# A change to a kernel

A Trainium2 kernel in raw Bass. Each change is traced through the code before it is run; then its result is given, and at the end why.

## The inputs

From the reference program:

~~~python
kernel_name = 'mk_macaron_d2_jaxref_r8_8a33c1'
~~~

The reference program's inputs, by name, type and shape:

~~~text
L0_attn_x: float32 [4, 512, 128]
L0_attn_in_proj_w: float32 [512, 128]
L0_attn_conv_w: float32 [256, 1, 4]
L0_attn_conv_b: float32 [256]
L0_attn_x_proj_w: float32 [33, 256]
L0_attn_dt_proj_w: float32 [256, 1]
L0_attn_dt_proj_b: float32 [256]
L0_attn_A_log: float32 [256, 16]
L0_attn_D: float32 [256]
L0_attn_out_proj_w: float32 [128, 256]
L0_ffn_w1_w: float32 [512, 128]
L0_ffn_w1_s: float32 [512]
L0_ffn_w2_w: float32 [512, 128]
L0_ffn_w2_s: float32 [512]
L0_ffn_h1_w: float32 [512, 512]
L0_ffn_h1_s: float32 [512]
L0_ffn_h2_w: float32 [512, 512]
L0_ffn_h2_s: float32 [512]
L0_ffn_w3_w: float32 [128, 512]
L0_ffn_w3_s: float32 [128]
L1_attn_Wq: float32 [128, 1024]
L1_attn_bq: float32 [1024]
L1_attn_Wkv: float32 [128, 256]
L1_attn_bkv: float32 [256]
L1_attn_Wo: float32 [1024, 128]
L1_ffn_gate_w: float32 [64, 128]
L1_ffn_gate_bias: float32 [64]
L1_ffn_Wg: float32 [64, 88, 128]
L1_ffn_Wu: float32 [64, 88, 128]
L1_ffn_Wd: float32 [64, 128, 88]
L1_ffn_Sg: float32 [176, 128]
L1_ffn_Su: float32 [176, 128]
L1_ffn_Sd: float32 [128, 176]
~~~

## The kernel

This version passes the check below. Parts that the changes do not touch are left out, as marked.

~~~python
from contextlib import ExitStack
import numpy as np
import concourse.bass as bass
from concourse import mybir
P = 128
T = 512
NB = 4
NT = T * NB
HID = 512
# ... lines 10 to 15 stand in the diff
CH = E * I // P
PAIRS = CH // 2
NTT = NT // P
# ... lines 19 to 27 left out
C_CONV, C_CB, C_DTW, C_DTB, C_D = 17, 25, 27, 29, 31
C_ALOG, C_BQ, C_BK, C_EPS = 33, 65, 73, 74
NCOL = 75
R_GB, R_BV, NROW = 0, 64, 192
K_ID, K_MASK, K_PE, K_TIE, K_ID64, K_ID32, NCONST = 0, 128, 256, 768, 832, 896, 928
W_G, W_U, W_H1, W_H2, W_3, NW = 0, 512, 1024, 3072, 5120, 5632
M_IN, M_X, M_OUT, NM = 0, 512, 578, 834
A_Q, A_K, A_V, A_O, NA = 0, 1024, 1152, 1280, 2304
S_R, S_G, S_U, NS = 0, 64, 240, 416
def program(nc, d):
    ctx = ExitStack()
    with ctx:
# ... lines 40 to 46 left out
        xn_lo = sb("xn_lo", [P, NT], F32R)
        ln_c = sb("ln_c", [P, NT])
        ln_t = sb("ln_t", [P, NT])
        cols = sb("cols", [P, NCOL])
        rows = sb("rows", [P, NROW])
        const = sb("const", [P, NCONST])
# ... lines 53 to 56 left out
        neg_a = sb("neg_a", [P, MC * DS])
        with ExitStack() as layer:
# ... lines 59 to 67 left out
            with ExitStack() as s:
                fb = keeper(s)
                m_raw = fb("m_raw", [P, NM])
                mh, ml = fb("mh", [P, NM], F32R), fb("ml", [P, NM], F32R)
# ... lines 72 to 78 stand in the diff
                dt = fb("dt", [P, 2, MC, T])
                du = fb("du", [P, 2, MC, T])
                g_hi = fb("g_hi", [P, MC, T], F32R)
                g_lo = fb("g_lo", [P, MC, T], F32R)
# ... lines 83 to 89 stand in the diff
                m_hc = ln_c[:, :].rearrange("p (k t) -> p k t", k=4)
                m_da = ln_t[:, :].rearrange("p (k t) -> p k t", k=4)
        with ExitStack() as layer:
# ... lines 93 to 132 left out
        ps = ctx.enter_context(nc.psum_tensor("ps", [P, 8, T], F32))
        ident = const[:, K_ID:K_ID + P]
# ... lines 135 to 162 left out
        F1, F2 = group("ffn", {"gate": 4 * NB, "up": 4 * NB, "silu": 4 * NB, "hidden": 4 * NB, "mid": 8 * NB, "gelu": 8 * NB,
                               "hid_hi": 12 * NB, "hid_lo": 12 * NB, "out": NB, "x_new": NB}, 2)
# ... lines 165 to 167 left out
        E1A, E1B, E2A, E2B = group("moe", {"wg_hi": CH, "wg_lo": CH, "wd_hi": CH, "wd_lo": CH, "x_new": 2}
                                   | {f"raw_in{c}": 16 * (CH // 4) for c in range(4)} | {f"rw_in{c}": 48 * (CH // 4) for c in range(4)}
                                   | dict.fromkeys("gate up silu gated weighted h_hi h_lo down".split(), TILES), 4)
# ... lines 171 to 177 stand in the diff
        block = ctx.enter_context(nc.Block())
        def end_phase(eng):
            eng.drain().then_inc(phase_end, 1)
        def start_phase(eng, k):
            eng.wait_ge(phase_end, 4 * k)
        def cut(b):
            return slice(b * T, (b + 1) * T)
        def mm3(pe, out, w_hi, w_lo, x_hi, x_lo, start, stop):
            pe.matmul(out, w_hi, x_hi, start=start, stop=False, skip_group_check=True)
            pe.matmul(out, w_hi, x_lo, start=False, stop=False, skip_group_check=True)
            return pe.matmul(out, w_lo, x_hi, start=False, stop=stop, skip_group_check=True)
        def split_hi(act, hi, full):
            return act.activation(hi, full, ACT.Identity)
        def split_lo(eng, lo, full, hi):
            return eng.tensor_tensor(lo, full, hi.bitcast(F32), ALU.subtract)
        def spin(pe, bank, n):
            for _ in range(n):
                pe.matmul(ps[:, bank, 0:P], mean_w[:, :], mean_w[:, :], start=True, stop=True, skip_group_check=True)
# ... lines 196 to 205 left out
        def ln_pe(pe, L, between=lambda b: None, arrive=lambda b: None):
            def mean(b):
                arrive(b)
                pe.matmul(ps[:, b, :], mean_w[:, :], x[:, cut(b)], start=True, stop=True).then_inc(L["mean"], 1)
# ... lines 210 to 231 left out
        def banks_free(pe, L):
            pe.wait_ge(*L("centred", NB))
            pe.wait_ge(*L("normed", NB))
        def ln_dve(dve, L, between=lambda step: None):
            def centre(b):
                dve.wait_ge(*L("mean", b + 1))
                dve.tensor_tensor(ln_c[:, cut(b)], x[:, cut(b)], ps[:, b, :], ALU.subtract).then_inc(L["centred"], 1)
# ... lines 239 to 244 left out
                dve.tensor_tensor(ln_c[:, cut(b)], ln_c[:, cut(b)], ps[:, 4 + b, :], ALU.mult).then_inc(L["normed"], 1)
# ... lines 246 to 261 left out
        def ln_act(act, L, between=lambda step: None):
# ... lines 263 to 292 left out
        def one_mean(pe, L, b, bank=MEAN_BANK):
            pe.matmul(ps[:, bank, :], mean_w[:, :], x[:, cut(b)], start=True, stop=True).then_inc(L["mean"], 1)
        def one_var(pe, L, b, bank=VAR_BANK):
# ... lines 296 to 300 left out
        def one_spread(pe, L, b, bank=SPREAD_BANK):
            spread_rstd(pe, L, b, bank)
        def one_centre(dve, L, b, bank=MEAN_BANK):
            dve.wait_ge(*L("mean", b + 1))
            dve.tensor_tensor(ln_c[:, cut(b)], x[:, cut(b)], ps[:, bank, :], ALU.subtract).then_inc(L["centred"], 1)
# ... lines 306 to 309 left out
        def one_normalise(dve, L, b, bank=SPREAD_BANK):
            dve.wait_ge(*L("spread", b + 1))
            dve.tensor_tensor(ln_c[:, cut(b)], ln_c[:, cut(b)], ps[:, bank, :], ALU.mult).then_inc(L["normed"], 1)
# ... lines 313 to 315 left out
        def one_deviation(act, L, b, bank=VAR_BANK):
# ... lines 317 to 360 left out
        def route_find(dve, b, k):
            one = [v.unsqueeze(2) for v in r_k]
            total = r_k[3][:, 0:4]
# ... lines 364 to 530 left out
        def weights_low(eng, k, part, parts):
            n = (FFN_CUTS[k + 1] - FFN_CUTS[k]) // parts
            w = slice(FFN_CUTS[k] + part * n, FFN_CUTS[k] + (part + 1) * n)
            split_lo(eng, wl[:, w], w_raw[:, w], wh[:, w]).then_inc(w_lo[k], 1)
# ... lines 535 to 538 left out
        def ffn_dve(dve, S, N, R, L):
            def split(i, layer_, o):
                q = 4 * layer_ + o
                dve.tensor_copy(hid_hi[:, layer_, o, :], f_h[:, o, :]).then_inc(S["hid_hi"], 1)
                dve.wait_ge(*S("hid_hi", 12 * i + q + 1))
                split_lo(dve, hid_lo[:, layer_, o, :], f_h[:, o, :], hid_hi[:, layer_, o, :]).then_inc(S["hid_lo"], 1)
            def block_(i):
                for o in range(HC):
                    dve.wait_ge(*S("up", 4 * i + o + 1))
                    dve.wait_ge(*S("silu", 4 * i + o + 1))
                    dve.scalar_tensor_tensor(f_h[:, o, :], ps[:, 4 + o, :], cols[:, C_W2 + o:C_W2 + o + 1], f_s[:, o, :],
                                             ALU.mult, ALU.mult).then_inc(S["hidden"], 1)
# ... lines 551 to 573 left out
                dve.scalar_tensor_tensor(x[:, cut(i)], ps[:, 3, :], w3_half[:, :], x[:, cut(i)], ALU.mult, ALU.add).then_inc(S["x_new"], 1)
            for i in range(NB):
                block_(i)
        def ffn_pool(pool, N, R, L, between=lambda b: None):
            if R:
                one_low(pool, L, LAST)
                moe_pool(pool, R)
# ... lines 581 to 601 stand in the diff
            pe.matmul(ps[:, FREE_BANK, :], mean_w[:, :], x[:, cut(b)], start=True, stop=True).then_inc(L["mean"], 1)
        def early_vars(pe, L):
            for b in range(NB - 1):
                pe.wait_ge(*L("squared", b + 1))
                for t in range(4):
                    last = pe.matmul(ps[:, FREE_BANK, 4 * b + t:4 * b + t + 1], normed_early(b)[1][:, t * P:(t + 1) * P], mean_w[:, 0:1],
                                     start=True, stop=True, skip_group_check=True)
                last.then_inc(L["var"], 1)
        def early_spread(pe, L, b):
            spread_rstd(pe, L, b, FREE_BANK)
        def early_centre(dve, L, b):
            dve.wait_ge(*L("mean", b + 1))
            dve.tensor_tensor(normed_early(b)[0], x[:, cut(b)], ps[:, FREE_BANK, :], ALU.subtract).then_inc(L["centred"], 1)
        def early_inverse(dve, L, b):
            r = rstd[:, 4 * b:4 * b + 4]
            dve.wait_ge(*L("dev", b + 1))
            dve.reciprocal(r, r).then_inc(L["inv"], 1)
        def early_normalise(dve, L, b):
            dve.wait_ge(*L("spread", b + 1))
            dve.tensor_tensor(normed_early(b)[0], normed_early(b)[0], ps[:, FREE_BANK, :], ALU.mult).then_inc(L["normed"], 1)
        def early_square(act, L, b):
            act.wait_ge(*L("centred", b + 1))
            act.activation(normed_early(b)[1], normed_early(b)[0], ACT.Square).then_inc(L["squared"], 1)
        def early_deviation(act, L, b):
            act.wait_ge(*L("var", NB - 1))
            act.activation(rstd[:, 4 * b:4 * b + 4], ps[:, FREE_BANK, 4 * b:4 * b + 4], ACT.Sqrt, bias=cols[:, C_EPS:C_EPS + 1]).then_inc(L["dev"], 1)
        def early_high(act, L, b):
            act.wait_ge(*L("normed", b + 1))
            split_hi(act, xn_hi[:, cut(b)], normed_early(b)[0]).then_inc(L["xn_hi"], 1)
        def early_low(pool, L, b):
            pool.wait_ge(*L("xn_hi", b + 1))
            split_lo(pool, xn_lo[:, cut(b)], normed_early(b)[0], xn_hi[:, cut(b)]).then_inc(L["xn_lo"], 1)
        def mix_pe(pe, L, N):
            def taps(i, m, bank, odd):
# ... lines 636 to 643 left out
            def z_proj(i, m, bank):
                w = slice(M_IN + (MC + m) * P, M_IN + (MC + m + 1) * P)
                mm3(pe, ps[:, bank, :], mh[:, w], ml[:, w], xn_hi[:, cut(i)], xn_lo[:, cut(i)], True, True).then_inc(M["zproj"], 1)
            def bc_proj(i, bank):
                pe.wait_ge(*M("xs_lo", 2 * i + 2))
                for m in range(MC):
                    w = slice(M_X + 33 * m + 1, M_X + 33 * m + 33)
                    last = mm3(pe, ps[0:2 * DS, bank, :], mh[:, w], ml[:, w], xs_hi[:, m, :], xs_lo[:, m, :], m == 0, m == MC - 1)
                last.then_inc(M["bcproj"], 1)
            def dt_proj(i, bank):
                for m in range(MC):
                    last = mm3(pe, ps[:, bank, :], dtw_hi[:, m, :], dtw_lo[:, m, :], xs_hi[:, m, :], xs_lo[:, m, :], m == 0, m == MC - 1)
                last.then_inc(M["dtproj"], 1)
# ... lines 657 to 665 left out
            z_proj(0, 0, 5)
            z_proj(0, 1, 4)
            pe.wait_ge(*M("conv", 1))
            taps(1, 0, 0, False)
            taps(1, 0, 1, True)
            bc_proj(0, 6)
            pe.wait_ge(*M("dt_w", 2))
            pe.wait_ge(*L("normed", NB))
# ... lines 674 to 787 stand in the diff
            def x_raw(i, m, bank):
                act.wait_ge(*M("x_even", 2 * i + m + 1))
                after(act, "ylin", 2 * (i - 2))
                act.activation(xc[:, i % 3, m, :], ps[:, bank, :], ACT.Identity, bias=conv_bias(m)).then_inc(M["xc_raw"], 1)
            def z_raw(i, m, bank):
                act.wait_ge(*M("zproj", 2 * i + m + 1))
                after(act, "gated", 2 * (i - 2))
                act.activation(sz[:, i % 3, m, :], ps[:, bank, :], ACT.Identity).then_inc(M["sz_raw"], 1)
            def x_silu(i):
                for m in range(MC):
# ... lines 798 to 804 stand in the diff
                act.wait_ge(*M("xc", 2 * i + 2))
                after(act, "dtproj", i)
                act.activation(xs_hi[:, :, :], xc[:, i % 3, :, :], ACT.Identity).then_inc(M["xs_hi"], 1)
# ... lines 808 to 813 stand in the diff
                for m in range(MC):
                    act.activation(dt[:, i % 2, m, :], ps[:, bank, :], ACT.Identity, scale=cols[:, C_DTW + m:C_DTW + m + 1],
# ... lines 816 to 822 stand in the diff
                act.activation(du[:, i % 2, :, :], du[:, i % 2, :, :], ACT.Exp, scale=-1.0).then_inc(M["e"], 1)
            def softplus_ln(i):
                act.wait_ge(*M("e", i + 1))
                act.activation(du[:, i % 2, :, :], du[:, i % 2, :, :], ACT.Ln, bias=1.0).then_inc(M["ln"], 1)
            load_table(act, ACT.Silu)
            x_raw(0, 0, 0)
# ... lines 829 to 841 stand in the diff
            softplus_exp(0)
# ... lines 843 to 901 stand in the diff
            for half, (src, dst) in enumerate(((mh, dtw_hi), (ml, dtw_lo))):
                v = src[:, M_X:M_X + 66].rearrange("p (m c) -> p m c", m=MC)[:, :, 0:1].bitcast(F32)
                dve.tensor_copy(dst[:, :, :], v.broadcast_to([P, MC, P])).then_inc(M["dt_w"], 1)
            one_inverse(dve, L, LAST)
            def odd_taps(i, m, bank):
                dve.wait_ge(*M("xc_raw", 2 * i + m + 1))
                dve.wait_ge(*M("x_odd", 2 * i + m + 1))
                dve.tensor_tensor(xc[:, i % 3, m, 1:T], ps[:, bank, 0:T - 1], xc[:, i % 3, m, 1:T], ALU.add).then_inc(M["conv"], 1)
            def bc_low(i, bank):
                dve.wait_ge(*M("bc_hi", i + 1))
                split_lo(dve, bc[2 * DS:4 * DS, cut(i)], ps[0:2 * DS, bank, :], bc[0:2 * DS, cut(i)]).then_inc(M["bc_lo"], 1)
            def softplus_end(i):
                dve.wait_ge(*M("ln", i + 1))
                dve.scalar_tensor_tensor(dt[:, i % 2, :, :], dt[:, i % 2, :, :], 0.0, du[:, i % 2, :, :], ALU.max, ALU.add).then_inc(M["dt"], 1)
            def dt_times_xc(i):
                dve.wait_ge(*M("dt", i + 1))
                dve.wait_ge(*M("xc", 2 * i + 2))
                dve.tensor_tensor(du[:, i % 2, :, :], dt[:, i % 2, :, :], xc[:, i % 3, :, :], ALU.mult).then_inc(M["du"], 1)
# ... lines 920 to 925 stand in the diff
            odd_taps(1, 0, 1)
            bc_low(0, 6)
            dve.wait_ge(*M("aexp", 1))
            dve.tensor_scalar(neg_a[:, :], neg_a[:, :], -1.0, None, ALU.mult).then_inc(M["aexp"], 1)
# ... lines 930 to 1020 stand in the diff
        ORDERED = tuple((j // 2, j % 2) for j in range(PER))
        CLOSING = tuple((j % 4, j // 4) for j in range(PER))
# ... lines 1023 to 1028 left out
        def gate_up(pe, S, half, t, gh, gl, uh, ul, b, rows_):
# ... lines 1030 to 1034 left out
            mm3(pe, ps[0:rows_, g, :], gh, gl, xn_hi[:, blk], xn_lo[:, blk], True, True).then_inc(S["gate"], 1)
            if not (isinstance(t, int) and t < 2):
                pe.wait_ge(*S("gated", done))
            mm3(pe, ps[0:rows_, u, :], uh, ul, xn_hi[:, blk], xn_lo[:, blk], True, True).then_inc(S["up"], 1)
# ... lines 1039 to 1043 left out
        def moe_pe(pe, S, half, R, L, ahead, N):
            first, second = ahead or (None, None)
            def down(t, dh, dl, b, buf, start, stop, rows_):
# ... lines 1047 to 1049 left out
                mm3(pe, ps[:, b, :], dh, dl, e_hi[0:rows_, buf, :], e_lo[0:rows_, buf, :], start, stop).then_inc(S["down"], 1)
# ... lines 1051 to 1065 left out
            def beside(t):
# ... lines 1067 to 1080 left out
                if t == 21 and first in L[1]:
                    pe.wait_ge(*L[0]("normed", first + 1))
# ... lines 1083 to 1159 left out
        def moe_act_tiles(act, S, half, R, L, ahead, N):
# ... lines 1161 to 1172 left out
            def beside(t):
# ... lines 1174 to 1260 left out
        def moe_pool_tiles(pool, S, half, R, L, ahead, N):
# ... lines 1262 to 1265 left out
            def beside(t):
                if first is None:
                    return
                if t == 18 and first in L[1]:
                    one_low(pool, L[0], first)
                if t == 20:
                    one_low(pool, L[0], second)
# ... lines 1273 to 1310 left out
        def moe_dve(dve, S, half, R, L, ahead, N):
# ... lines 1312 to 1318 left out
                dve.tensor_tensor(e_h[0:I, buf, :], e_s[0:I, buf, :], ps[0:I, bank, :], ALU.mult).then_inc(S["gated"], 1)
# ... lines 1320 to 1328 left out
                dve.tensor_tensor(ps[:, bank, :], e_s[:, buf, :], ps[:, 5, :], ALU.mult).then_inc(S["gated"], 1)
# ... lines 1330 to 1334 left out
            def beside(t):
# ... lines 1336 to 1391 left out
            dve.scalar_tensor_tensor(x[:, blk], ps[:, b, :], 0.5, x[:, blk], ALU.mult, ALU.add).then_inc(S["x_new"], 1)
# ... lines 1393 to 1472 left out
        def att_pe(pe, S, L, half, then, k):
# ... lines 1474 to 1531 left out
            def out_proj(i, h):
                pe.wait_ge(*A("o_lo", 8 * i + h + 1))
                if h == 0:
                    pe.wait_ge(*A("x_new", i))
                    pe.wait_ge(*L("normed", begin + 2))
                w = slice(A_O + h * P, A_O + (h + 1) * P)
                mm3(pe, ps[:, 7, :], ah[:, w], al[:, w], o_hi[:, h % 2, :], o_lo[:, h % 2, :], h == 0, h == HEADS - 1)\
                    .then_inc(A["y"], 1)
# ... lines 1540 to 1703 left out
                dve.tensor_tensor(x[:, blk], x[:, blk], ps[:, 7, :], ALU.add).then_inc(A["x_new"], 1)
# ... lines 1705 to 1714 left out
        def att_pool(pool, L, half, then, k):
            begin = 2 * half
            def k_low(i):
                pool.wait_ge(*A("k_hi", i + 1))
                split_lo(pool, k_lo[:, :], kv32[:, 0, :], k_hi[:, :]).then_inc(A["k_lo"], 1)
# ... lines 1720 to 1723 left out
            def q_low(i, h):
                pool.wait_ge(*A("q_hi", 8 * i + h + 1))
                split_lo(pool, q_lo[:, h % 2, :], q32[:, h % 2, :], q_hi[:, h % 2, :]).then_inc(A["q_lo"], 1)
            def o_low(i, h):
                pool.wait_ge(*A("o_hi", 8 * i + h + 1))
                split_lo(pool, o_lo[:, h % 2, :], o32[:, :], o_hi[:, h % 2, :]).then_inc(A["o_lo"], 1)
# ... lines 1730 to 1756 left out
        def _(sp):
            sp.dma_start(x[:, 0:T], d["x"][:, 0:T]).then_inc(x_in0, 16)
            sp.dma_start(cols[:, :], d["cols"]).then_inc(loaded, 16)
            sp.dma_start(const[:, 0:P], d["const"][:, 0:P]).then_inc(loaded, 16)
            sp.dma_start(x[:, T:NT], d["x"][:, T:NT]).then_inc(x_in, 16)
            for k in range(3):
                w = slice(FFN_CUTS[k], FFN_CUTS[k + 1])
                sp.dma_start(w_raw[:, w], d["ffn"][:, w]).then_inc(ffn_in[k], 16)
            sp.dma_start(const[:, P:NCONST], d["const"][:, P:NCONST]).then_inc(loaded_late, 16)
            sp.dma_start(rows[:, :], d["rows"]).then_inc(loaded_late, 16)
            sp.wait_ge(primed_all, 1)
            sp.wait_ge(w_lo[0], 1)
            sp.wait_ge(w_lo[1], 2)
# ... lines 1770 to 1775 stand in the diff
            start_phase(sp, 3)
            moe_load(sp, E1A, 0, 0, R1, (2, 3))
            moe_load_first(sp, E1B, 1, R1, E1A)
# ... lines 1779 to 1782 left out
            for b in range(2):
                sp.wait_ge(*E2A("x_new", b + 1))
                sp.dma_start(d["out"][:, cut(b)], x[:, cut(b)]).then_inc(stored, 16)
            moe_load(sp, E2B, 1, 1, R2, None)
            for b in range(2):
                sp.wait_ge(*E2B("x_new", b + 1))
                sp.dma_start(d["out"][:, cut(2 + b)], x[:, cut(2 + b)]).then_inc(stored, 16)
# ... lines 1790 to 1821 left out
        def _(act):
# ... lines 1823 to 1825 left out
            def split_weights(k):
                w = slice(FFN_CUTS[k], FFN_CUTS[k + 1])
                act.wait_ge(ffn_in[k], 16)
                split_hi(act, wh[:, w], w_raw[:, w]).then_inc(w_hi[k], 1)
# ... lines 1830 to 1966 left out
def kernel(**a):
# ... lines 1968 to 1975 left out
    arrays = {
# ... lines 1977 to 1987 left out
        "cols": np.concatenate(
            [column(a[f + n]) for n in ("w1_s", "w2_s", "h1_s", "h2_s", "w3_s")]
            + [a[m + "conv_w"].reshape(MC, P, 4).transpose(1, 0, 2).reshape(P, -1), column(a[m + "conv_b"]),
               column(a[m + "dt_proj_w"].reshape(-1)), column(a[m + "dt_proj_b"]), column(a[m + "D"]),
               a[m + "A_log"].reshape(MC, P, DS).transpose(1, 0, 2).reshape(P, -1),
               column(a[t + "bq"]), column(a[t + "bkv"][:P]), np.zeros((P, 1), np.float32)], axis=1),
        "rows": np.concatenate([np.broadcast_to(a[r + "gate_bias"], (P, E)), np.broadcast_to(a[t + "bkv"][P:], (P, P))], axis=1),
    }
    arrays["const"] = constants()
    arrays = {f"in_{k}": np.ascontiguousarray(v) for k, v in arrays.items()}
# ... lines 1998 to 2003 stand in the diff
    return np.ascontiguousarray(got.T).reshape(NB, T, P)
~~~

## The check

Each version is built for the chip and then run in the instruction-level simulator with its race detector on. The run must end, and the outputs must be finite and agree with the reference within bounds. A version can fail by a data race, a semaphore race, a deadlock, NaN or inf, wrong values, a read of memory that it has not written, or a refusal by the build. The simulator fills memory that was never written with NaN and refuses most reads of bytes that still belong to an earlier tile. The race detector takes semaphore waits and drains, with what follows from them, as order. Queue order serves between TensorE's matmuls and transposes, except in the row-tile case below; on another engine it does not order a compute instruction's write after an earlier compute instruction's read, whatever the distance. It also counts as data races, when nothing orders them, two engines on one PSUM bank and 32-partition quadrant, reads included; two matmuls from different row tiles of one tiling mode into one bank and quadrant; and two Pool instructions in which different Q7 cores both read or both write the same 16 partitions, the cores being counted from each operand's start partition. A wait on an engine's compute instruction covers its earlier compute instructions. Most reads of SBUF or PSUM bytes last written under another tensor's name are refused, padding included.

## Change 1, to the kernel above

~~~diff
--- before.py
+++ after.py
@@ -10,6 +10,7 @@
 HC = HID // P
 DS = 16
 MC = 2
+C_RING = 4
 HEADS = 8
 E, I = 64, 88
 NG = 8
@@ -72,7 +73,7 @@
                 dtw_hi = fb("dtw_hi", [P, MC, P], F32R)
                 dtw_lo = fb("dtw_lo", [P, MC, P], F32R)
                 cwh, cwl = fb("cwh", [P, 4, MC * P], F32R), fb("cwl", [P, 4, MC * P], F32R)
-                sel_bc = fb("sel_bc", [P, 2 * DS, P], F32R)
+                sel_bc = fb("sel_bc", [P, DS, P], F32R)
                 bc = fb("bc", [P, NT], F32R)
                 xc = fb("xc", [P, 3, MC, T])
                 sz = fb("sz", [P, 3, MC, T])
@@ -83,7 +84,8 @@
                 xs_hi = fb("xs_hi", [P, MC, T], F32R)
                 xs_lo = fb("xs_lo", [P, MC, T], F32R)
                 m_y = fb("m_y", [P, MC, T])
-                m_c = fb("m_c", [P, 2, T])
+                m_c = fb("m_c", [P, C_RING, T])
+                bc_f = fb("bc_f", [2 * DS, T])
                 m_h = fb("m_h", [P, 4, T])
                 taps_raw = m_h[:, 0:2, :].rearrange("p a (b c) -> p (a b) c", c=MC * P)
                 taps_w = m_h[:, 2:4, :].rearrange("p a (b c) -> p (a b) c", c=MC * P)
@@ -171,7 +173,7 @@
         M, = group("mix", dict.fromkeys((
             "raw_in taps_in w_hi w_lo cw cw_hi cw_lo dt_w sel_set x_even x_odd conv zproj xc_raw sz_raw xc sz xs_hi xs_lo "
             "bcproj dtproj bc_hi bc_lo v vabs e ln dt du b_spread c_spread da db h c_copy hc y_sum ylin "
-            "gated g_hi g_lo out x_new aexp bc_zero").split(), 0), 1)
+            "gated g_hi g_lo out x_new aexp bc_zero bc_full c_out da_zero c_in0 c_in1 c_in2 c_in3").split(), 0), 1)
         A, = group("att", dict.fromkeys((
             "mask k_add kp vp k32 k_hi k_lo v32 v_hi v_lo qp q32 q_hi q_lo s "
             "min p inv pn pt pt_hi pt_lo o o32 o_hi o_lo y x_new").split(), 0), 1)
@@ -581,21 +583,21 @@
             for b in range(NB - 1):
                 between(b)
                 one_low(pool, N, b)
-        ITEMS = DS * MC
-        DEEP = 4
-        B_BANKS, C_BANK, FREE_BANK, SPREAD_AHEAD = (0, 1, 3, 7), 2, 6, 3
+        B_BANK, FREE_BANK = 7, 6
+        def two(k):
+            return slice(MC * (k % 2), MC * (k % 2) + MC)
+        def of_both(row):
+            return row.unsqueeze(1).broadcast_to([P, MC, T])
+        def in_line(pair):
+            return pair.rearrange("p m t -> p (m t)")
         def after(eng, name, n):
             if n > 0:
                 eng.wait_ge(*M(name, n))
-        def scan_items(item, beside, finish):
+        def scan_pairs(item, side):
             for i in range(NB):
-                for q in range(ITEMS):
-                    item(i, q)
-                    if i:
-                        finish(i - 1, q)
-                    beside(i, q)
-            for q in range(13):
-                finish(NB - 1, q)
+                for n in range(DS):
+                    item(i, n)
+                    side(i, n)
         def normed_early(b):
             return ((xc[:, 1, 0, :], xc[:, 1, 1, :]), (sz[:, 1, 0, :], sz[:, 1, 1, :]), (dt[:, 0, 0, :], dt[:, 0, 1, :]))[b]
         def early_mean(pe, L, b):
@@ -674,114 +676,102 @@
             dt_proj(0, 7)
             taps(1, 1, 2, False)
             taps(1, 1, 3, True)
-            def spread_b(i, q):
-                if q >= ITEMS:
-                    i, q = i + 1, q - ITEMS
-                if i < NB:
-                    after(pe, "h", 32 * i + q + 1 - DEEP)
-                    if q < SPREAD_AHEAD:
-                        pe.wait_ge(*M("bc_lo", i + 1))
-                    pe.matmul(ps[:, B_BANKS[q % DEEP], :], sel_bc[:, q // MC, :], bc[:, cut(i)], start=True, stop=True).then_inc(M["b_spread"], 1)
-            def spread_c(i, n):
+            def spread_b(i, n):
                 if n >= DS:
                     i, n = i + 1, n - DS
                 if i < NB:
-                    after(pe, "c_copy", 16 * i + n)
-                    pe.matmul(ps[:, C_BANK, :], sel_bc[:, DS + n, :], bc[:, cut(i)], start=True, stop=True).then_inc(M["c_spread"], 1)
-            def ahead(i, q):
+                    after(pe, "db", DS * i + n)
+                    if n == 0:
+                        pe.wait_ge(*M("bc_lo", i + 1))
+                    pe.matmul(ps[:, B_BANK, :], sel_bc[:, n, :], bc[:, cut(i)], start=True, stop=True).then_inc(M["b_spread"], 1)
+            def out_proj(i):
+                for m in range(MC):
+                    pe.wait_ge(*M("g_lo", 2 * i + m + 1))
+                    w = slice(M_OUT + m * P, M_OUT + (m + 1) * P)
+                    last = mm3(pe, ps[:, FREE_BANK, :], mh[:, w], ml[:, w], g_hi[:, m, :], g_lo[:, m, :], m == 0, m == MC - 1)
+                last.then_inc(M["out"], 1)
+            def side(i, n):
+                if i + 1 < NB:
+                    if n == 4:
+                        after(pe, "conv", 4 if i == 0 else 2 * i + 4)
+                        bc_proj(i + 1, FREE_BANK)
+                    if n == 5:
+                        pe.wait_ge(*M("bc_lo", i + 2))
+                        pe.wait_ge(*M("bc_full", i + 2))
+                        dt_proj(i + 1, FREE_BANK)
+                    if n == 6:
+                        pe.wait_ge(*M("v", 2 * i + 4))
+                        z_proj(i + 1, 0, FREE_BANK)
+                    if n == 7:
+                        pe.wait_ge(*M("sz_raw", 2 * i + 3))
+                        z_proj(i + 1, 1, FREE_BANK)
+                    if n == 9 and i:
+                        pe.wait_ge(*M("sz_raw", 2 * i + 4))
+                        out_proj(i - 1)
+                if i + 2 < NB:
+                    if n == 10:
+                        pe.wait_ge(*M("sz_raw", 2 * i + 4))
+                        after(pe, "x_new", i)
+                        pe.wait_ge(*L("xn_lo", i + 3))
+                        taps(i + 2, 0, FREE_BANK, False)
+                    if n == 11:
+                        pe.wait_ge(*M("xc_raw", 2 * i + 5))
+                        taps(i + 2, 0, FREE_BANK, True)
+                    if n == 12:
+                        pe.wait_ge(*M("conv", 2 * i + 5))
+                        taps(i + 2, 1, FREE_BANK, False)
+                    if n == 13:
+                        pe.wait_ge(*M("xc_raw", 2 * i + 6))
+                        taps(i + 2, 1, FREE_BANK, True)
                 if i == NB - 1:
-                    if q == 0:
-                        pe.wait_ge(*M("v", 2 * NB))
+                    if n == 1:
+                        pe.wait_ge(*M("x_new", NB - 2))
                         early_mean(pe, N, 0)
-                    if q == 4:
+                    if n == 3:
                         pe.wait_ge(*N("centred", 1))
                         early_mean(pe, N, 1)
-                    if q == 13:
+                    if n == 9:
+                        pe.wait_ge(*N("centred", 2))
+                        out_proj(i - 1)
+                    if n == 10:
                         pe.wait_ge(*M("x_new", NB - 1))
                         early_mean(pe, N, 2)
-                    if q == 17:
+                    if n == 12:
+                        pe.wait_ge(*N("centred", 3))
                         early_vars(pe, N)
-                    if q in (22, 25, 28):
-                        b = (q - 22) // 3
+                    if n >= 13:
+                        b = n - 13
                         if b:
                             pe.wait_ge(*N("normed", b))
                         early_spread(pe, N, b)
-                if i + 1 < NB:
-                    if q in (0, 2):
-                        if q == 0:
-                            pe.wait_ge(*M("conv", 2 * i + 4))
-                        else:
-                            pe.wait_ge(*M("sz_raw", 2 * i + 1))
-                        z_proj(i + 1, q // 2, FREE_BANK)
-                    if q == 14:
-                        pe.wait_ge(*M("sz_raw", 2 * i + 2))
-                        after(pe, "x_new", i)
-                        bc_proj(i + 1, FREE_BANK)
-                    if q == 18:
-                        pe.wait_ge(*M("bc_lo", i + 2))
-                        dt_proj(i + 1, FREE_BANK)
-                if i + 2 < NB:
-                    if q == 21:
-                        pe.wait_ge(*M("v", 2 * i + 4))
-                        pe.wait_ge(*L("xn_lo", i + 3))
-                        taps(i + 2, 0, FREE_BANK, False)
-                    if q == 23:
-                        pe.wait_ge(*M("xc_raw", 2 * i + 5))
-                        taps(i + 2, 0, FREE_BANK, True)
-                    if q == 26:
-                        pe.wait_ge(*M("conv", 2 * i + 5))
-                        taps(i + 2, 1, FREE_BANK, False)
-                    if q == 28:
-                        pe.wait_ge(*M("xc_raw", 2 * i + 6))
-                        taps(i + 2, 1, FREE_BANK, True)
-            def item(i, q):
-                n, m = q // MC, q % MC
-                spread_b(i, q + SPREAD_AHEAD)
-                if m == 1:
-                    spread_c(i, n + 2)
-                elif i == 0 and n == 0:
-                    spread_c(0, 1)
-                ahead(i, q)
-                if q:
-                    total(i, q - 1)
+            def total(i, n):
+                for m in range(MC):
+                    if n == 0:
+                        after(pe, "ylin", 2 * i + m - 1)
+                        if i == 0:
+                            pe.wait_ge(*M("sz_raw", MC - m))
+                    if m == 0:
+                        pe.wait_ge(*M("hc", DS * i + n + 1))
+                    pe.matmul(ps[:, 4 + m, :], ident, m_hc[:, MC * (n % 2) + m, :], start=(n == 0), stop=(n == DS - 1),
+                              skip_group_check=True).then_inc(M["y_sum"], 1)
+            def item(i, n):
+                spread_b(i, n + 2)
+                if n:
+                    side(i, n)
+                    total(i, n - 1)
                 elif i:
-                    total(i - 1, ITEMS - 1)
-            def total(i, q):
-                n, m = q // MC, q % MC
-                if n == 0:
-                    after(pe, "ylin", 2 * i + m - 1)
-                pe.wait_ge(*M("hc", 32 * i + q + 1))
-                pe.matmul(ps[:, 4 + m, :], ident, m_hc[:, q % DEEP, :], start=(n == 0), stop=(n == DS - 1),
-                          skip_group_check=True).then_inc(M["y_sum"], 1)
-            def finish(i, q):
-                if q == 0 and i == NB - 1:
-                    total(i, ITEMS - 1)
-                if q == 10:
-                    if i == NB - 1:
-                        spin(pe, 0, 12)
-                    if i + 2 < NB:
-                        pe.wait_ge(*M("sz_raw", 2 * i + 4))
-                    elif i + 1 < NB:
-                        pe.wait_ge(*N("centred", 2))
-                    else:
-                        pe.wait_ge(*N("normed", NB - 1))
-                    for m in range(MC):
-                        pe.wait_ge(*M("g_lo", 2 * i + m + 1))
-                        w = slice(M_OUT + m * P, M_OUT + (m + 1) * P)
-                        last = mm3(pe, ps[:, FREE_BANK, :], mh[:, w], ml[:, w], g_hi[:, m, :], g_lo[:, m, :], m == 0, m == MC - 1)
-                    last.then_inc(M["out"], 1)
+                    total(i - 1, DS - 1)
             pe.wait_ge(*M("sel_set", 1))
             pe.wait_ge(*M("bc_zero", 1))
             pe.wait_ge(*L("normed", NB))
             pe.wait_ge(*M("v", 2))
-            pe.wait_ge(*M("conv", 3))
-            for q in range(SPREAD_AHEAD - 1):
-                spread_b(0, q)
-            pe.wait_ge(*M("conv", 4))
-            spread_c(0, 0)
-            spread_b(0, SPREAD_AHEAD - 1)
-            pe.wait_ge(*M("sz", 2))
-            scan_items(item, lambda i, q: None, finish)
+            spread_b(0, 0)
+            spread_b(0, 1)
+            scan_pairs(item, lambda i, n: None)
+            total(NB - 1, DS - 1)
+            pe.wait_ge(*N("normed", NB - 1))
+            spin(pe, B_BANK, 12)
+            out_proj(NB - 1)
         def mix_act(act, L, N):
             def conv_bias(m):
                 return cols[:, C_CB + m:C_CB + m + 1]
@@ -798,7 +788,7 @@
                     act.wait_ge(*M("conv", 2 * i + m + 1))
                     act.activation(xc[:, i % 3, m, :], xc[:, i % 3, m, :], ACT.Silu).then_inc(M["xc"], 1)
             def z_silu(i):
-                act.wait_ge(*M("sz_raw", 2 * i))
+                act.wait_ge(*M("sz_raw", 2 * i + 2))
                 for m in range(MC):
                     act.activation(sz[:, i % 3, m, :], sz[:, i % 3, m, :], ACT.Silu).then_inc(M["sz"], 1)
             def x_high(i):
@@ -808,6 +798,9 @@
             def bc_high(i, bank):
                 act.wait_ge(*M("bcproj", i + 1))
                 act.activation(bc[0:2 * DS, cut(i)], ps[0:2 * DS, bank, :], ACT.Identity).then_inc(M["bc_hi"], 1)
+            def bc_full(i, bank):
+                after(act, "c_out", 16 * i)
+                act.activation(bc_f[:, :], ps[0:2 * DS, bank, :], ACT.Identity).then_inc(M["bc_full"], 1)
             def step_raw(i, bank):
                 act.wait_ge(*M("dtproj", i + 1))
                 after(act, "da", 32 * (i - 1))
@@ -816,7 +809,7 @@
                                    bias=cols[:, C_DTB + m:C_DTB + m + 1]).then_inc(M["v"], 1)
             def softplus_abs(i):
                 act.wait_ge(*M("v", 2 * i + 2))
-                after(act, "db", 32 * (i - 1))
+                after(act, "db", DS * (i - 1))
                 act.activation(du[:, i % 2, :, :], dt[:, i % 2, :, :], ACT.Abs).then_inc(M["vabs"], 1)
             def softplus_exp(i):
                 act.wait_ge(*M("vabs", i + 1))
@@ -829,13 +822,11 @@
             x_raw(0, 1, 2)
             x_silu(0)
             x_high(0)
-            for m in range(MC):
-                act.wait_ge(*M("zproj", m + 1))
-                act.activation(sz[:, 0, m, :], ps[:, 5 - m, :], ACT.Silu).then_inc(M["sz"], 1)
             load_table(act, ACT.Exp)
             one_high(act, L, LAST)
             x_raw(1, 0, 0)
             bc_high(0, 6)
+            bc_full(0, 6)
             step_raw(0, 7)
             softplus_abs(0)
             act.activation(neg_a[:, :], cols[:, C_ALOG:C_ALOG + MC * DS], ACT.Exp).then_inc(M["aexp"], 1)
@@ -843,59 +834,61 @@
             softplus_ln(0)
             x_raw(1, 1, 2)
             act.wait_ge(*M("aexp", 2))
-            def item(i, q):
-                n, m = q // MC, q % MC
-                if q == 0:
+            def item(i, n):
+                if n == 0:
                     act.wait_ge(*M("dt", i + 1))
-                after(act, "h", 32 * i + q + 1 - DEEP)
-                act.activation(m_da[:, q % DEEP, :], dt[:, i % 2, m, :], ACT.Exp,
-                               scale=neg_a[:, m * DS + n:m * DS + n + 1]).then_inc(M["da"], 1)
-                if m == 1:
-                    act.wait_ge(*M("c_spread", 16 * i + n + 1))
-                    after(act, "hc", 32 * i + 2 * n - 2)
-                    act.activation(m_c[:, n % 2, :], ps[:, C_BANK, :], ACT.Identity).then_inc(M["c_copy"], 1)
-            def ahead(i, q):
+                    if i == 0:
+                        act.wait_ge(*M("da_zero", 1))
+                after(act, "h", DS * i + n - 1)
+                for m in range(MC):
+                    act.activation(m_da[:, MC * (n % 2) + m, m:T], dt[:, i % 2, m, m:T], ACT.Exp,
+                                   scale=neg_a[:, m * DS + n:m * DS + n + 1]).then_inc(M["da"], 1)
+            def side(i, n):
+                if i == 0 and n == 0:
+                    for m in range(MC):
+                        z_raw(0, m, 5 - m)
+                if n == 1:
+                    if i + 1 < NB:
+                        x_silu(i + 1)
+                    z_silu(i)
+                if i + 1 < NB:
+                    if n == 2:
+                        x_high(i + 1)
+                    if n == 5:
+                        bc_high(i + 1, FREE_BANK)
+                        bc_full(i + 1, FREE_BANK)
+                    if n == 6:
+                        step_raw(i + 1, FREE_BANK)
+                    if n == 7:
+                        z_raw(i + 1, 0, FREE_BANK)
+                    if n == 8:
+                        z_raw(i + 1, 1, FREE_BANK)
+                    if n == 9:
+                        softplus_abs(i + 1)
+                        softplus_exp(i + 1)
+                    if n == 10:
+                        softplus_ln(i + 1)
+                if n == 7 and i:
+                    gate_high(i - 1)
+                if i + 2 < NB and n in (11, 13):
+                    x_raw(i + 2, (n - 11) // 2, FREE_BANK)
                 if i == NB - 1:
-                    if q in (6, 10, 18):
-                        early_square(act, N, (6, 10, 18).index(q))
-                    if q == 21:
+                    if n in (2, 5, 12):
+                        early_square(act, N, (2, 5, 12).index(n))
+                    if n == 13:
                         for b in range(NB - 1):
                             early_deviation(act, N, b)
-                    if q in (28, 31):
-                        early_high(act, N, (q - 28) // 3)
-                if i + 1 < NB:
-                    if q == 4:
-                        z_raw(i + 1, 0, FREE_BANK)
-                    if q == 7:
-                        z_raw(i + 1, 1, FREE_BANK)
-                    if q == 10:
-                        x_silu(i + 1)
-                        z_silu(i + 1)
-                    if q == 11:
-                        x_high(i + 1)
-                    if q == 18:
-                        bc_high(i + 1, FREE_BANK)
-                    if q == 22:
-                        step_raw(i + 1, FREE_BANK)
-                    if q == 23:
-                        softplus_abs(i + 1)
-                        softplus_exp(i + 1)
-                    if q == 25:
-                        softplus_ln(i + 1)
-                if i + 2 < NB:
-                    if q == 24:
-                        x_raw(i + 2, 0, FREE_BANK)
-                    if q == 30:
-                        x_raw(i + 2, 1, FREE_BANK)
-            def finish(i, q):
-                if q == 0 and i == NB - 1:
-                    early_high(act, N, NB - 2)
-                if q == 9:
-                    after(act, "out", i)
-                    for m in range(MC):
-                        act.wait_ge(*M("gated", 2 * i + m + 1))
-                        split_hi(act, g_hi[:, m, :], m_y[:, m, :]).then_inc(M["g_hi"], 1)
-            scan_items(item, ahead, finish)
+                    if n == 15:
+                        early_high(act, N, 0)
+            def gate_high(i):
+                after(act, "out", i)
+                for m in range(MC):
+                    act.wait_ge(*M("gated", 2 * i + m + 1))
+                    split_hi(act, g_hi[:, m, :], m_y[:, m, :]).then_inc(M["g_hi"], 1)
+            scan_pairs(item, side)
+            early_high(act, N, 1)
+            early_high(act, N, 2)
+            gate_high(NB - 1)
         def mix_dve(dve, L, N):
             one_centre(dve, L, LAST)
             dve.wait_ge(*M("w_lo", 1))
@@ -920,6 +913,7 @@
             odd_taps(0, 0, 1)
             odd_taps(0, 1, 3)
             one_normalise(dve, L, LAST)
+            dve.memset(m_da.rearrange("p (k m) t -> p k m t", m=MC)[:, :, 1, 0:1], 0.0).then_inc(M["da_zero"], 1)
             dve.wait_ge(*M("xs_hi", 1))
             for m in range(MC):
                 split_lo(dve, xs_lo[:, m, :], xc[:, 0, m, :], xs_hi[:, m, :]).then_inc(M["xs_lo"], 1)
@@ -930,91 +924,101 @@
             softplus_end(0)
             odd_taps(1, 1, 3)
             dt_times_xc(0)
-            def input_term(i, q):
-                if q == ITEMS:
-                    i, q = i + 1, 0
+            def input_term(i, n):
+                if n == DS:
+                    i, n = i + 1, 0
                 if i < NB:
-                    if q == 0:
+                    if n == 0:
                         dve.wait_ge(*M("du", i + 1))
-                    bank = ps[:, B_BANKS[q % DEEP], :]
-                    dve.wait_ge(*M("b_spread", 32 * i + q + 1))
-                    dve.tensor_tensor(bank, du[:, i % 2, q % MC, :], bank, ALU.mult).then_inc(M["db"], 1)
-            def item(i, q):
-                input_term(i, q + 1)
-                dve.wait_ge(*M("da", 32 * i + q + 1))
-                dve.wait_ge(*M("db", 32 * i + q + 1))
-                after(dve, "hc", 32 * i + q + 1 - DEEP)
-                dve.tensor_tensor_scan(m_h[:, q % DEEP, :], m_da[:, q % DEEP, :], ps[:, B_BANKS[q % DEEP], :], 0.0,
+                    dve.wait_ge(*M("b_spread", DS * i + n + 1))
+                    dve.tensor_tensor(ps[:, two(n), :], du[:, i % 2, :, :], of_both(ps[:, B_BANK, :]), ALU.mult).then_inc(M["db"], 1)
+            def y_linear(i):
+                for m in range(MC):
+                    dve.wait_ge(*M("y_sum", 32 * i + 31 + m))
+                    dve.scalar_tensor_tensor(m_y[:, m, :], xc[:, i % 3, m, :], cols[:, C_D + m:C_D + m + 1], ps[:, 4 + m, :],
+                                             ALU.mult, ALU.add).then_inc(M["ylin"], 1)
+            def x_add(i):
+                dve.wait_ge(*M("out", i + 1))
+                dve.tensor_tensor(x[:, cut(i)], x[:, cut(i)], ps[:, FREE_BANK, :], ALU.add).then_inc(M["x_new"], 1)
+            def item(i, n):
+                input_term(i, n + 1)
+                if n == 1 and i:
+                    y_linear(i - 1)
+                dve.wait_ge(*M("da", 32 * i + 2 * n + 2))
+                dve.wait_ge(*M("db", DS * i + n + 1))
+                after(dve, "hc", DS * i + n - 1)
+                dve.tensor_tensor_scan(in_line(m_h[:, two(n), :]), in_line(m_da[:, two(n), :]), in_line(ps[:, two(n), :]), 0.0,
                                        ALU.mult, ALU.add).then_inc(M["h"], 1)
-            def ahead(i, q):
+            def side(i, n):
+                if i + 1 < NB:
+                    if n == 4:
+                        bc_low(i + 1, FREE_BANK)
+                    if n == 12:
+                        softplus_end(i + 1)
+                    if n == 13:
+                        dt_times_xc(i + 1)
+                if i and n == 9:
+                    x_add(i - 1)
+                if i + 2 < NB and n in (11, 14):
+                    odd_taps(i + 2, (n - 11) // 3, FREE_BANK)
                 if i == NB - 1:
-                    if q in (2, 6, 15):
-                        early_centre(dve, N, (2, 6, 15).index(q))
-                    if q in (21, 22, 23):
-                        early_inverse(dve, N, q - 21)
-                    if q in (24, 27, 30):
-                        early_normalise(dve, N, (q - 24) // 3)
-                if i + 1 < NB:
-                    if q == 17:
-                        bc_low(i + 1, FREE_BANK)
-                    if q == 26:
-                        softplus_end(i + 1)
-                    if q == 28:
-                        dt_times_xc(i + 1)
-                if i + 2 < NB:
-                    if q in (25, 31):
-                        odd_taps(i + 2, (q - 25) // 6, FREE_BANK)
-            def finish(i, q):
-                if q == 1:
-                    for m in range(MC):
-                        dve.wait_ge(*M("y_sum", 32 * i + 31 + m))
-                        dve.scalar_tensor_tensor(m_y[:, m, :], xc[:, i % 3, m, :], cols[:, C_D + m:C_D + m + 1], ps[:, 4 + m, :],
-                                                 ALU.mult, ALU.add).then_inc(M["ylin"], 1)
-                if q == 2 and i == NB - 1:
-                    dve.wait_ge(*M("sz", 2 * i + 2))
-                    for m in range(MC):
-                        dve.wait_ge(*M("ylin", 2 * i + m + 1))
-                        dve.tensor_tensor(m_y[:, m, :], m_y[:, m, :], sz[:, i % 3, m, :], ALU.mult).then_inc(M["gated"], 1)
-                if q == 5 and i == NB - 1:
-                    for m in range(MC):
-                        dve.wait_ge(*M("g_hi", 2 * i + m + 1))
-                        split_lo(dve, g_lo[:, m, :], m_y[:, m, :], g_hi[:, m, :]).then_inc(M["g_lo"], 1)
-                if q == 12:
-                    dve.wait_ge(*M("out", i + 1))
-                    dve.tensor_tensor(x[:, cut(i)], x[:, cut(i)], ps[:, FREE_BANK, :], ALU.add).then_inc(M["x_new"], 1)
+                    if n in (1, 3, 10):
+                        early_centre(dve, N, (1, 3, 10).index(n))
+                    if n == 12:
+                        for b in range(NB - 1):
+                            early_inverse(dve, N, b)
+                    if n >= 13:
+                        early_normalise(dve, N, n - 13)
             input_term(0, 0)
-            scan_items(item, ahead, finish)
+            scan_pairs(item, side)
+            i = NB - 1
+            y_linear(i)
+            dve.wait_ge(*M("sz", 2 * i + 2))
+            for m in range(MC):
+                dve.wait_ge(*M("ylin", 2 * i + m + 1))
+                dve.tensor_tensor(m_y[:, m, :], m_y[:, m, :], sz[:, i % 3, m, :], ALU.mult).then_inc(M["gated"], 1)
+            for m in range(MC):
+                dve.wait_ge(*M("g_hi", 2 * i + m + 1))
+                split_lo(dve, g_lo[:, m, :], m_y[:, m, :], g_hi[:, m, :]).then_inc(M["g_lo"], 1)
+            x_add(i)
         def mix_pool(pool, N):
-            pool.tensor_copy(sel_bc[:, :, :], const[:, K_ID32:K_ID32 + 2 * DS].unsqueeze(2).broadcast_to([P, 2 * DS, P]))\
+            pool.tensor_copy(sel_bc[:, :, :], const[:, K_ID32:K_ID32 + DS].unsqueeze(2).broadcast_to([P, DS, P]))\
                 .then_inc(M["sel_set"], 1)
-            def item(i, q):
-                n = q // MC
-                pool.wait_ge(*M("h", 32 * i + q + 1))
-                if q % MC == 0:
-                    pool.wait_ge(*M("c_copy", 16 * i + n + 1))
-                after(pool, "y_sum", 32 * i + q + 1 - DEEP)
-                pool.tensor_tensor(m_hc[:, q % DEEP, :], m_h[:, q % DEEP, :], m_c[:, n % 2, :], ALU.mult).then_inc(M["hc"], 1)
+            def item(i, n):
+                pool.wait_ge(*M("h", DS * i + n + 1))
+                pool.wait_ge(*M(f"c_in{n % C_RING}", 16 * (DS // C_RING * i + n // C_RING + 1)))
+                after(pool, "y_sum", 32 * i + 2 * n - 2)
+                pool.tensor_tensor(m_hc[:, two(n), :], m_h[:, two(n), :], of_both(m_c[:, n % C_RING, :]), ALU.mult).then_inc(M["hc"], 1)
             def x_low(i, m):
                 pool.wait_ge(*M("xs_hi", i + 1))
                 split_lo(pool, xs_lo[:, m, :], xc[:, i % 3, m, :], xs_hi[:, m, :]).then_inc(M["xs_lo"], 1)
-            def ahead(i, q):
-                if i == NB - 1 and q in (27, 30):
-                    early_low(pool, N, (q - 27) // 3)
-                if i + 1 < NB and q in (10, 11):
-                    x_low(i + 1, q - 10)
-            def finish(i, q):
-                if i < NB - 1:
-                    if q in (2, 3):
-                        m = q - 2
-                        pool.wait_ge(*M("sz", 2 * i + 2))
-                        pool.wait_ge(*M("ylin", 2 * i + m + 1))
-                        pool.tensor_tensor(m_y[:, m, :], m_y[:, m, :], sz[:, i % 3, m, :], ALU.mult).then_inc(M["gated"], 1)
-                    if q in (6, 7):
-                        m = q - 6
-                        pool.wait_ge(*M("g_hi", 2 * i + m + 1))
-                        split_lo(pool, g_lo[:, m, :], m_y[:, m, :], g_hi[:, m, :]).then_inc(M["g_lo"], 1)
-            scan_items(item, ahead, finish)
-            early_low(pool, N, NB - 2)
+            def side(i, n):
+                if i + 1 < NB and n in (1, 2):
+                    x_low(i + 1, n - 1)
+                if i and n in (3, 4):
+                    m = n - 3
+                    pool.wait_ge(*M("sz", 2 * i))
+                    pool.wait_ge(*M("ylin", 2 * i - 1 + m))
+                    pool.tensor_tensor(m_y[:, m, :], m_y[:, m, :], sz[:, (i - 1) % 3, m, :], ALU.mult).then_inc(M["gated"], 1)
+                if i and n in (6, 7):
+                    m = n - 6
+                    pool.wait_ge(*M("g_hi", 2 * i - 1 + m))
+                    split_lo(pool, g_lo[:, m, :], m_y[:, m, :], g_hi[:, m, :]).then_inc(M["g_lo"], 1)
+            scan_pairs(item, side)
+            for b in range(NB - 1):
+                early_low(pool, N, b)
+        def mix_load_c(sp):
+            def store(i):
+                sp.wait_ge(*M("bc_full", i + 1))
+                sp.dma_start(d["c_rows"][:, cut(i)], bc_f[DS:2 * DS, :]).then_inc(M["c_out"], 16)
+            store(0)
+            for i in range(NB):
+                sp.wait_ge(*M("c_out", 16 * (i + 1)))
+                for n in range(DS):
+                    after(sp, "hc", DS * i + n + 1 - C_RING)
+                    sp.dma_start(m_c[:, n % C_RING, :], d["c_rows"][n:n + 1, cut(i)].broadcast_to([P, T])).then_inc(M[f"c_in{n % C_RING}"], 16)
+                    if n == 11 and i + 1 < NB:
+                        store(i + 1)
         SCALE = float(P) ** -0.5
         SHARED, PER, AHEAD, SLOTS = 2, 8, 3, 4
         ROUNDS = CH // SLOTS
@@ -1770,6 +1774,7 @@
             sp.wait_ge(*F1("out", 1))
             sp.dma_start(m_raw[:, 0:NM], d["mixer"]).then_inc(M["raw_in"], 16)
             sp.dma_start(taps_raw, d["taps"].rearrange("p (j c) -> p j c", j=4)).then_inc(M["taps_in"], 16)
+            mix_load_c(sp)
             start_phase(sp, 2)
             moe_load_small(sp, R1)
             moe_load_first(sp, E1A, 0, R1, None)
@@ -1998,6 +2003,7 @@
     nc = bacc.Bacc("TRN2", target_bir_lowering=False, num_devices=1)
     d = {k[3:]: nc.dram_tensor(k, v.shape, F32, kind="ExternalInput").ap() for k, v in arrays.items()}
     d["rw_rows"] = nc.dram_tensor("rw_rows", (2, E, NT), F32).ap()
+    d["c_rows"] = nc.dram_tensor("c_rows", (DS, NT), F32).ap()
     d["out"] = nc.dram_tensor("out", (P, NT), F32, kind="ExternalOutput").ap()
     program(nc, d)
     got = run_bass_kernel_spmd(nc, [arrays], core_ids=[0]).results[0]["out"]
~~~

### Trace

1. The diff, hunk by hunk.
 - `C_RING = 4` is added. `sel_bc` shrinks from 32 to 16 rows of P, `m_c` grows from 2 to 4 rows of T, and `bc_f [32, T]` is new.
 - Semaphores `bc_full c_out da_zero c_in0..3` are new.
 - Scan helpers: one B bank (7), FREE_BANK 6, and pairs of slots by `two(n)`. `scan_pairs` replaces `scan_items`.
 - PE: `spread_c` is gone, `spread_b` writes bank 7, the side work is rescheduled, and the waits on `conv` 3 and 4 before the scan are removed.
 - ACT: `z_silu`, the new `bc_full` (bank 6 to `bc_f`), Exp on `m_da` in pairs from column `m`, and the z path of block 0 moved.
 - DVE: memset of two `m_da` columns, `input_term` from bank 7 into banks 0-1 or 2-3, and a scan over 1024 elements.
 - Pool: paired product with `m_c`. SP: `mix_load_c` stores C to DRAM `c_rows` and broadcasts it back. The kernel gains the DRAM tensor.

2. Space. Per partition, `sel_bc` gives back 16·128·4 = 8192 bytes, `m_c` takes 2·512·4 = 4096, and `bc_f` takes 2048. The net is 2048 bytes less, so no space refusal comes from here.

3. Does the long scan carry state from m=0 into m=1? `in_line` joins two [P,T] rows. Element 512 uses `m_da[..., 1, 0]`, which the memset sets to 0 in slots 1 and 3, and ACT writes only `m:T`. The state there is 0·h + db, a restart. ACT waits `da_zero` at i=0, n=0. The arithmetic closes.

4. Operands of `input_term`. The output is `ps[:, two(n), :]`, in0 is SBUF `du`, and in1 is bank 7 broadcast. That is one PSUM input, within the limit the Trainium skill's PSUM page gives VectorE, and the output is 4-byte. The scan also has one PSUM input. No operand fault shows.

5. The C path. `bc_full(i)` writes `bc_f`. SP waits `bc_full` i+1, stores rows 16-31, and then waits `c_out` 16·(i+1) before reading `c_rows`. ACT rewrites `bc_f` only after `c_out` 16·i. Load n waits `hc` 16i+n-3, the last reader of slot n%4: at i=0, n=4 that is `hc` 1, at i=1, n=0 it is `hc` 13. Pool waits `c_in0` 16 at n=0 and 32 at n=4, with one semaphore per slot. This is ordered.

6. Who else touches bank 6 while `bc_full` reads it? The ACT lines for block 0 run `x_raw(1, 0, 0)`, `bc_high(0, 6)`, `bc_full(0, 6)`. `bc_full` reads `ps[0:2 * DS, bank, :]`, partitions 0-31 of bank 6. Its only guard is `after(act, "c_out", 16 * i)`, which at i=0 emits no wait.
 DVE runs `odd_taps(1, 0, 1)` and then `bc_low(0, 6)`. `bc_low` waits `M("bc_hi", i + 1)`, here 1, and reads `ps[0:2 * DS, bank, :]`, the same bank and quadrant.
 `bc_hi` reaches 1 when `bc_high` completes, and `bc_full` comes after that on ACT. `odd_taps` waits `xc_raw` 3, which is earlier on ACT than `bc_high`. So DVE may read bank 6 while ACT reads it.

7. Could something order the two in either direction? `bc_low` has no wait on `bc_full`, and `bc_full` has none on `bc_lo`. The wait on both, `pe.wait_ge(*M("bc_full", i + 2))` beside `bc_lo`, sits on PE and only protects the next matmul. The later blocks have the same pair: ACT `side(i, 5)` runs `bc_high` then `bc_full`, and DVE `side(i, 4)` runs `bc_low`, which starts on `bc_hi`. The Trainium skill's PSUM page says a ScalarE read together with a VectorE read of one bank × quadrant raises the collision, and the check counts reads. This is a bank conflict that nothing orders, in block 0.

8. Bank 7 and the first spread. `dt_proj(0, 7)` is read by `step_raw`, and PE waits `v` 2 before `spread_b(0, 0)`. Later spreads wait `db` n, so DVE has finished reading the bank. It closes.

9. Banks 0-3 at the hand-over, with the `conv` waits gone. `odd_taps(1, 0, 1)` and `odd_taps(1, 1, 3)` read banks 1 and 3 on DVE, and ACT reads banks 0 and 2 before `xc_raw` 3 and 4, which DVE waits. `input_term(0, 0)` waits `du` 1, a DVE instruction after both `odd_taps`, so the wait covers them. It closes.

10. Reuse of banks 0-1 inside the scan. Item 0 on DVE is `input_term(0,1)` (db 2) and then scan 0, which reads banks 0-1 (h 1). Item 1 begins with `input_term(0,2)`, which writes banks 0-1. Is that write after scan 0's read? Its one wait is `b_spread` 3. PE issues that spread in its item 0 after waiting `db` 2, and db 2 is issued before scan 0. PE's `hc` wait, in `total`, comes later. No DVE wait so far names `h` or `hc`: `after(dve, "hc", ...)` in item 0 is for -1, and it follows `input_term` in each item. In general `input_term(n+1)` knows only `db` n+1, older than scan n-1, and `hc` n-2, from scan n-3. The old code had PE wait `h` before each spread. Here the DVE write follows a DVE read with queue order alone, which the check does not accept. A second data race.

11. Remaining waits for a hang. `total(0,0)` waits `sz_raw` 2 and then 1, supplied by ACT `side(0,0)`. `bc_proj(1)` at n=4 waits `xs_lo` 4, from Pool at n=1, 2 after ACT `x_high` at n=2. At (1,1) DVE runs `y_linear(0)` on `y_sum` 31 and 32, from PE item (1,0), whose spread needs only db 18 from DVE item (1,0). No cycle is found in these trips.

12. Ranking. The two-engine read of bank 6 in step 6 comes first, before the scan starts, and holds on every schedule because no wait ties the two reads. The unordered rewrite of banks 0-1 in step 10 follows at the second scan item. Both are data races. The forecast is a data race, most likely first on bank 6 between `bc_full` and `bc_low`.

Verdict before the run: it fails with a data race (chance of passing: 4 in 100).

### Result

The version failed with a data race.

~~~text
PsumBankConflict: PSUM bank conflict (core 0): DVE READ(ps) and the earlier Activation READ(ps) both use PSUM bank 6, partitions 0-31, and nothing orders them: the earlier instruction is Activation instruction #95 and engine DVE is only synchronized with Activation instructions through #94.
Prior Instruction I-9958 : ACT Activation out=[dt.float32@bc_f_set:[[512, 32], [1, 512]]] in=[dt.float32@ps_set+3072:[[4096, 32], [1, 512]], 0, 1, 0] func=ActivationFunctionType.Identity  update:S[mix_bc_full]++1
Current Instruction I-14298 : DVE TensorTensor wait:S[mix_bc_hi]>=2 out=[dt.float32r@bc_set+65536:[[2048, 32], [1, 512]]] in=[dt.float32@ps_set+3072:[[4096, 32], [1, 512]], dt.float32@bc_set:[[2048, 32], [1, 512]]] op=AluOpType.subtract  update:S[mix_bc_lo]++1
~~~

## Trying a fix

Steps 6 and 7 found this. Activation #95, writing `bc_f`, is `bc_full(0, 6)`; DVE's `bc_lo` instruction is `bc_low(0, 6)`, whose `bc_hi` wait reaches only #94, `bc_high`. `bc_low` must wait on `bc_full`. The patch also gives `input_term` the wait that step 10 misses.

~~~diff
--- before.py
+++ after.py
@@ -902,5 +902,5 @@
                 dve.tensor_tensor(xc[:, i % 3, m, 1:T], ps[:, bank, 0:T - 1], xc[:, i % 3, m, 1:T], ALU.add).then_inc(M["conv"], 1)
             def bc_low(i, bank):
-                dve.wait_ge(*M("bc_hi", i + 1))
+                dve.wait_ge(*M("bc_full", i + 1))
                 split_lo(dve, bc[2 * DS:4 * DS, cut(i)], ps[0:2 * DS, bank, :], bc[0:2 * DS, cut(i)]).then_inc(M["bc_lo"], 1)
             def softplus_end(i):
@@ -931,4 +931,5 @@
                     if n == 0:
                         dve.wait_ge(*M("du", i + 1))
+                    after(dve, "h", DS * i + n - 1)
                     dve.wait_ge(*M("b_spread", DS * i + n + 1))
                     dve.tensor_tensor(ps[:, two(n), :], du[:, i % 2, :, :], of_both(ps[:, B_BANK, :]), ALU.mult).then_inc(M["db"], 1)
~~~

`bc_full` follows `bc_high` on ACT, so its count covers both reads of bank 6 and the write of `bc`. In block 1 onward DVE waits for ACT side 5, which needs only the scan of item 3, already issued. The wait for `h` 16i+n-1 covers the scan of item n-2, issued earlier on DVE, so it cannot hang. The remaining risk is another fault in the rescheduled side work or the new DMAs, partly on left-out lines. Chance of passing: 66 in 100.

The patched version passed the check.

The patched version passed the check, but was not run on a chip. It cures the read conflict by ordering `bc_low` after `bc_full`; ordering the two reads the other way would also remove it. The `h` wait was not tested alone, so step 10's race is not proven by a run. The forecast's "needs only the scan of item 3" is false: ACT side 5 also waits `bcproj` and, in `bc_full`, `c_out`.

## Why change 1 failed

The deciding rule, that two engines' reads of one bank and quadrant count, is in the check and the Trainium skill's PSUM page. Before the change `bc_high` was the only ACT read of the `bc_proj` result in that bank, and the `bc_hi` wait covered it. A run on the chip can go wrong too: that page measures ScalarE-read against VectorE-read as `PSUM_COLLISION`, with mostly wrong data when the accesses overlap.

The trace in hindsight. Steps 6 and 7 decided it: the right pair, the right bank and block 0, with no wait in either direction.

Step 10's second race was never reported, since the check stopped at the first fault. Its arithmetic recounts: `input_term(0, 2)` rewrites banks 0-1 knowing `db` 2, while scan 0 signals `h` 1. The patched version does not have it, because `after(dve, "h", DS * i + n - 1)` makes that call wait `h` 1.

To carry over. When a change adds a second read of a PSUM bank on one engine, check that every access of another engine to that bank and quadrant is ordered against the added read too, before it or after it. A wait on the earlier read, whose result the other engine consumes, does not cover the later one.
